# A change to a kernel

A Trainium2 kernel in raw Bass. Each change is traced through the code before it is run; then its result is given, and at the end why.

## The inputs

From the reference program:

~~~python
kernel_name = 'mk_seq_preln_d1_jaxref_r8_bb5e73'
~~~

The reference program's inputs, by name, type and shape:

~~~text
L0_attn_x: float32 [4, 1024, 128]
L0_attn_Wp: float32 [128, 128]
L0_attn_bp: float32 [128]
L0_attn_Wq: float32 [128, 128]
L0_attn_bq: float32 [128]
L0_attn_Wk: float32 [128, 128]
L0_attn_bk: float32 [128]
L0_attn_Wv: float32 [128, 128]
L0_attn_bv: float32 [128]
L0_attn_Wo: float32 [128, 128]
L0_attn_bo: float32 [128]
L0_ffn_shared_w1: float32 [512, 128]
L0_ffn_shared_b1: float32 [512]
L0_ffn_shared_w2: float32 [128, 512]
L0_ffn_shared_b2: float32 [128]
L0_ffn_router_w: float32 [8, 128]
L0_ffn_router_b: float32 [8]
L0_ffn_spec_w1: float32 [8, 512, 128]
L0_ffn_spec_b1: float32 [8, 512]
L0_ffn_spec_w2: float32 [8, 128, 512]
L0_ffn_spec_b2: float32 [8, 128]
~~~

## The kernel

This version passes the check below. Parts that the changes do not touch are left out, as marked.

~~~python
import concourse.bass as bass
from concourse import mybir
from contextlib import ExitStack
P = 128
BATCHES, SEQ, D = 4, 1024, 128
TOKENS = BATCHES * SEQ
HEADS = 16
HEAD_DIM = D // HEADS
NEIGH = 3
FF = 512
FC = FF // P
EXPERTS = 8
EPS = 1e-5
TB = SEQ // P
TILES = TOKENS // P
GROUPS = P // HEADS
GT = SEQ // GROUPS
SLOT = 512
SJ = SLOT // P
# ... lines 20 to 23 left out
SLOT_TILES = 2 * TOKENS // SLOT + EXPERTS - 1
PAD_TOKEN = 4 * TOKENS
SH_TILES = TOKENS // SLOT
def preln_local_attention_moe(nc, x, attn_w, bo, sw1_t, sb1, sw2_t, sb2, rb,
                              ew1_t, ew2_t, eb, out):
    fp32, fp32r = mybir.dt.float32, mybir.dt.float32r
    bf16, int32 = mybir.dt.bfloat16, mybir.dt.int32
    ALU = mybir.AluOpType
    ACT = mybir.ActivationFunctionType
    X = mybir.AxisListType.X
# ... lines 34 to 36 left out
    with ExitStack() as ctx:
        def sb(name, shape, dt=fp32):
            return ctx.enter_context(nc.sbuf_tensor(name, shape, dt))
        def sem(name):
            return ctx.enter_context(nc.semaphore(name))
        bank = [ctx.enter_context(nc.psum_tensor(f"bank{i}", [P, 512], fp32)) for i in range(8)]
        ident = sb("ident", [P, P])
        score_mask = sb("score_mask", [P, 2 * P - HEADS])
        expand = sb("expand", [P, GROUPS, P], fp32r)
        before = sb("before", [P, P], bf16)
# ... lines 47 to 54 left out
        at = [0]
# ... lines 56 to 65 left out
        x_all = sb("x_all", [P, TILES, D])
# ... lines 67 to 75 left out
        b_tile = sb("b_tile", [P, SLOT_TILES, FC + 1])
        sb1_sb = sb("sb1_sb", [P, FC])
        sb2_sb = sb("sb2_sb", [P, 1])
        raw = [sb(f"raw{i}", [P, FF]) for i in range(2)]
# ... lines 80 to 87 left out
        at = [0]
# ... lines 89 to 96 left out
        q_sb = piece(SEQ)
        k_sb = piece(SEQ + 2)
        v_sb = [piece(SEQ + 2) for _ in range(2)]
        prod = piece(NEIGH * SEQ).rearrange("p (n t) -> p n t", n=NEIGH)
# ... lines 101 to 103 left out
        at[0] = 0
# ... lines 105 to 110 left out
        passed_n = piece(SLOT_TILES * EXPERTS).rearrange("p (s e) -> p s e", e=EXPERTS)
        at[0] = 0
        y_back = [piece(2 * 4 * D).rearrange("p (t kd) -> p t kd", t=4) for _ in range(TILES // 4)]
        warm = sb("warm", [P, 8])
        st = sb("st", [P, TB, 6])
        mv = sb("mv", [P, TILES, 2])
        rstd = sb("rstd", [P, TILES])
        shift = sb("shift", [P, TILES])
        st2 = sb("st2", [P, TB, 6])
        mv2 = sb("mv2", [P, TB, 2])
# ... lines 121 to 127 left out
        p_hi = sb("p_hi", [P, NEIGH, GT], fp32r)
        p_lo = sb("p_lo", [P, NEIGH, GT], fp32r)
# ... lines 130 to 144 left out
        slot_expert = sb("slot_expert", [P, SLOT_TILES])
# ... lines 146 to 153 left out
        SH_OUT = 7
        scores_at = bank[2][:, 0:NEIGH * GT]
# ... lines 156 to 161 left out
        x_in = [sem(f"x_in{b}") for b in range(BATCHES)]
        w_in = sem("w_in")
        bias_in = sem("bias_in")
        raw_in = [sem(f"raw_in{i}") for i in range(2)]
        raw_hi = sem("raw_hi")
        raw_lo = sem("raw_lo")
        const_ready = sem("const_ready")
        pool_step, dve_step = sem("pool_step"), sem("dve_step")
# ... lines 170 to 172 left out
        stat1, norm1 = sem("stat1"), sem("norm1")
# ... lines 174 to 177 left out
        prod_done = sem("prod_done")
# ... lines 179 to 182 left out
        spread = sem("spread")
        weighted_v = sem("weighted_v")
        pow1, shift1_done = sem("pow1"), sem("shift1_done")
        pad_ready = sem("pad_ready")
        y_ready = sem("y_ready")
        resid = sem("resid")
# ... lines 189 to 197 left out
        scattered = [sem(f"scattered{c}") for c in range(BATCHES)]
        ends_known = sem("ends_known")
        tables = sem("tables")
        biases = sem("biases")
# ... lines 202 to 229 left out
            def link(ins):
                n[0] += 1
                ins.then_inc(signal, 1)
                eng.wait_ge(signal, n[0])
            return link
        def wait(eng, signal, value):
            if not isinstance(value, int) or value > 0:
                eng.wait_ge(signal, value)
        def steady(eng, first, last, step):
            assert first % 2 == 0 and (last - first) % 2 == 1
            with eng.Fori(0, (last - first + 1) // 2) as pair:
                for par in range(2):
                    step(eng, pair * 2 + (first + par), par, pair + first // 2)
        def pipeline(eng, tiles, ahead, behind, step, done=0):
            first, last = behind + behind % 2, tiles - 1 - ahead
            if (last - first) % 2 == 0:
                last -= 1
            for i in range(done - ahead, first):
                step(eng, i, i % 2, i // 2)
            steady(eng, first, last, step)
            for i in range(last + 1, tiles + behind):
                step(eng, i, i % 2, i // 2)
        def runs(i, back, tiles):
            return not isinstance(i, int) or 0 <= i - back < tiles
# ... lines 254 to 261 stand in the diff
            return weighted if c < BATCHES - 1 or half == 0 else prod_as_weighted
        def shared_tiles(b):
            return range((b - 2) * SEQ // SLOT, (b - 1) * SEQ // SLOT) if b >= 2 else ()
        SH_FIRST_LEFT = (BATCHES - 2) * SEQ // SLOT
        SH_ROOMY = SH_FIRST_LEFT + 1
        def sh_bank(i, c):
            return bank[c % 2] if i < SH_ROOMY else bank[(0, 1, 3, 4)[c]]
        def sh_hidden(i, c):
            return raw[c % 2][:, :] if i < SH_ROOMY else h_sb[:, c, :]
        def sh_yt(i):
            return raw[0][:, :] if i < SH_ROOMY else yt[i % 2]
        def sh_chunk_before(i, c):
            return FC * i + c - (1 if i < SH_ROOMY else c if i == SH_ROOMY else 3)
        def raw_piece(n):
            if n < 2:
                src, dst = (sw1_t, sw2_t)[n], sw
                e = None
            else:
                e = (n - 2) // 2
                src, dst = (ew1_t, ew2_t)[n % 2][e], w_all[:, e]
            dst = sw[:, :, :] if e is None else w_all[:, e, :, :]
            return src, dst[:, 2 * (n % 2), :], dst[:, 2 * (n % 2) + 1, :]
        @block.sync
        def _(sp):
            for b in range(BATCHES):
                sp.dma_start(x_all[:, b * TB:(b + 1) * TB, :],
                             x[b].rearrange("(t p) d -> p t d", p=P)).then_inc(x_in[b], 16)
                if b == 0:
                    sp.wait_ge(x_in[0], 16)
            for n in range(WEIGHT_PIECES):
                wait(sp, raw_lo, n - 1)
                src = raw_piece(n)[0]
                if n % 2:
                    sp.dma_start(raw[n % 2][:, :].rearrange("p (c d) -> p c d", c=FC),
                                 src.rearrange("(c p) d -> p c d", p=P)).then_inc(raw_in[n % 2], 16)
                else:
                    sp.dma_start(raw[n % 2][:, :], src).then_inc(raw_in[n % 2], 16)
# ... lines 299 to 307 left out
            sp.wait_ge(raw_lo, WEIGHT_PIECES)
            sp.wait_ge(sh.up, FC * SH_TILES)
            def load_weights(sp, i, par, half, layer):
                k = i + 1
                if runs(i, -1, SLOT_TILES):
                    e = sp.value_load(slot_w[0:1, bass.ds(k, 1)], min_val=0, max_val=EXPERTS - 1)
                    wait(sp, (ex.up, ex.down)[layer], FC * (k - 1))
# ... lines 315 to 318 left out
            def load_rows(sp, i, par, half):
                k = i + 2
                if runs(i, -2, SLOT_TILES):
                    wait(sp, ex.tin, k - 1)
                    wait(sp, ex.idx, k - 1)
# ... lines 324 to 343 left out
            for g in range(TILES // 4):
                sp.wait_ge(summed, g + 1)
                sp.dma_start(out_view(g), x_all[:, g * 4:(g + 1) * 4, :]).then_inc(out_done, 16)
            sp.wait_ge(out_done, 16 * (TILES // 4))
        @block.gpsimd
        def _(pool):
# ... lines 350 to 356 left out
            def add_bo(b):
                pool.wait_ge(norm1, b + 1)
                pool.wait_ge(w_in, W_LOADS)
                xb = x_all[:, b * TB:(b + 1) * TB, :]
                g.tensor_tensor(xb, xb, bo_bc[:, :].unsqueeze(1).to_broadcast([P, TB, D]), ALU.add)\
                    .then_inc(bo_added, 1)
# ... lines 363 to 368 stand in the diff
            def scale1(b):
                cols = slice(b * TB, (b + 1) * TB)
                pool.wait_ge(stat1, b + 1)
                link(g.tensor_scalar_add(rstd[:, cols], mv[:, cols, 1], EPS))
                g.tensor_tensor(rstd[:, cols], rstd[:, cols], half_neg[:, cols], ALU.pow).then_inc(pow1, 1)
            def products(b):
# ... lines 375 to 382 stand in the diff
                                 base=HEAD_DIM * (P - HEADS), pattern=[[-HEAD_DIM, 2 * P - HEADS]],
                                 channel_multiplier=1))
            link(g.affine_select(out=score_mask[:, :], in_=score_mask[:, :], compare_op=ALU.is_ge, fill=0.0,
                                 base=HEAD_DIM - 1 - HEAD_DIM * (P - HEADS),
                                 pattern=[[HEAD_DIM, 2 * P - HEADS]], channel_multiplier=-1))
            link(g.memset(expand_raw[:, :], 0.0))
            link(g.affine_select(out=expand_raw[:, :], in_=expand_raw[:, :], compare_op=ALU.not_equal,
                                 fill=1.0, base=0, pattern=[[-HEADS, GROUPS], [-1, HEADS], [0, HEAD_DIM]],
                                 channel_multiplier=1))
            link(g.tensor_copy(expand[:, :, :].rearrange("p g d -> p (g d)"), expand_raw[:, :]))
# ... lines 393 to 399 left out
            link(g.tensor_copy(base[:, :], region_start[:, :]))
            link(g.iota(slot_no[:, :], pattern=[[1, SLOT_TILES]], base=0, channel_multiplier=0,
                        allow_small_or_imprecise_dtypes=True))
# ... lines 403 to 409 stand in the diff
                if POOL_PRODUCTS <= b < BATCHES:
                    products(b)
                for _ in range(PIECES_AT[b]):
                    split_weights(next(pieces))
                if b >= 2:
# ... lines 415 to 417 left out
                    link(g.iota(rows[c % 2][:, :, D:D + 1], pattern=[[2 * P, TB], [0, 1]], base=2 * c * SEQ,
# ... lines 419 to 421 left out
                    if c == BATCHES - 1:
                        link(g.memset(pad_rows, 0.0))
                        link(g.memset(pad_rows[:, :, D:D + 1], float(PAD_TOKEN)))
                        g.memset(pad_rows[:, :, D + 1:D + 2], -1.0).then_inc(pad_ready, 1)
# ... lines 426 to 432 left out
            def put_tile(pool, i, par, half):
                k = i - 2
                if runs(i, 2, SLOT_TILES):
                    wait(pool, ex.y_out[par], (half - 1) * 16 * SJ)
                    pool.wait_ge(ex.idx, k + 1)
                    g.tensor_copy(y_row[par][:, :], y_rows[:, bass.ds(k * SJ, SJ)]).then_inc(ex.row, 1)
# ... lines 439 to 447 left out
            for g4 in range(TILES // 4):
                pool.wait_ge(scaled, g4 + 1)
                pool.wait_ge(second_in, g4 + 1)
                part = x_all[:, g4 * 4:(g4 + 1) * 4, :]
                g.tensor_tensor(part, y_back[g4][:, :, D:2 * D], part, ALU.add).then_inc(summed, 1)
        @block.scalar
        def _(act):
            a = nc.scalar
            act.dma_start(attn_sb[:, :], attn_w).then_inc(w_in, 16)
            act.dma_start(bo_bc[:, :], bo.rearrange("(a n) -> a n", a=1).to_broadcast([P, D])).then_inc(w_in, 16)
            act.dma_start(rb_bc[:, :], rb.rearrange("(a n) -> a n", a=1).to_broadcast([P, EXPERTS])).then_inc(w_in, 16)
# ... lines 459 to 461 left out
            def transposed2(act, a, c):
                if 0 <= c < BATCHES:
                    for j in range(2):
                        act.wait_ge(t2_ready, 2 * c + j + 1)
                        a.activation(xt_hi[:, c * SEQ + j * 512:c * SEQ + (j + 1) * 512], bank[5 + j][:, :],
                                     ACT.Copy).then_inc(xt_hi_done, 1)
# ... lines 468 to 474 stand in the diff
                    last = a.activation(dst[:, t, 0:D], x_all[:, b * TB + t, :], ACT.Identity,
                                        bias=sh[:, src_tile + t:src_tile + t + 1],
                                        scale=r[:, src_tile + t:src_tile + t + 1])
                last.then_inc(done, 1)
            def norm1_batch(b):
                wait(act, proj_ready, 8 * (b - 1) + 2 if b else 0)
                act.wait_ge(shift1_done, b + 1)
                norm(b, b * TB, rstd, shift, xn, norm1)
            def load_function(function):
                col = warm_uses[0]
                warm_uses[0] += 1
                a.activation(warm[:, col:col + 1], mv[:, 0, 0:1], function)
            warm_uses = [0]
            def shared_gelu(i):
                for c in range(FC):
                    n = FC * i + c
                    act.wait_ge(sh.up, n + 1)
                    if i != SH_ROOMY:
                        wait(act, sh.h_lo, sh_chunk_before(i, c))
                    if c == 0 and i < SH_ROOMY:
                        act.wait_ge(raw_lo, WEIGHT_PIECES)
                        wait(act, sh.tout, i)
                    bias = sb1_sb[:, c:c + 1]
                    a.activation(sh_hidden(i, c), sh_bank(i, c)[:, :], ACT.Gelu_apprx_tanh, bias=bias)
                    wait(act, sh.down, n - FC + 1)
                    a.activation(h_hi[:, c, :], sh_bank(i, c)[:, :], ACT.Gelu_apprx_tanh, bias=bias)\
                        .then_inc(sh.gelu, 1)
            def shared_out(i):
                act.wait_ge(sh.down, FC * (i + 1))
                wait(act, sh.tout, i - 1)
                a.activation(sh_yt(i), bank[SH_OUT][:, :], ACT.Identity, bias=sb2_sb[:, 0:1]).then_inc(sh.yt, 1)
            norm1_batch(0)
            act.wait_ge(comb_ready, 1)
            a.activation(wcomb[:, :], bank[0][:, 0:3 * D], ACT.Copy).then_inc(comb_w, 1)
            def evacuate(b, j):
# ... lines 510 to 512 left out
                if which == 0:
                    a.activation(dst, bank[j % 2][:, :], ACT.Copy).then_inc(proj_out, 1)
                else:
                    a.activation(dst, bank[j % 2][:, :], ACT.Identity, bias=bcomb[:, which - 1:which],
                                 scale=SCALE if which == 1 else 1.0).then_inc(proj_out, 1)
            def halo(b, buf, uses, done):
                act.wait_ge(proj_out, 8 * b + uses)
                a.activation(buf[:, 0:1], buf[:, SEQ:SEQ + 1], ACT.Copy)
                a.activation(buf[:, SEQ + 1:SEQ + 2], buf[:, 1:2], ACT.Copy).then_inc(done, 1)
            def exp_scores(c):
                act.wait_ge(shifted, c + 1)
                a.activation(soft[:, :, :], soft[:, :, :], ACT.Exp).then_inc(exps, 1)
            for b in range(BATCHES):
# ... lines 526 to 532 stand in the diff
                evacuate(b, 3)
                if b >= 1:
                    exp_scores(b - 1)
                evacuate(b, 4)
# ... lines 537 to 543 stand in the diff
                transposed2(act, a, b - 2)
                if b == 2:
                    act.wait_ge(bias_in, 16 * 3)
                for i in shared_tiles(b - 1)[1:]:
# ... lines 548 to 552 left out
                if b + 1 < BATCHES:
                    norm1_batch(b + 1)
                for i in shared_tiles(b)[:1]:
                    shared_out(i)
                for i in shared_tiles(b)[1:]:
# ... lines 558 to 565 stand in the diff
                shared_out(i - 1)
                shared_gelu(i)
                if i == SH_FIRST_LEFT:
                    transposed2(act, a, BATCHES - 1)
            shared_out(SH_TILES - 1)
            def slot_act(act, i, par, half):
                ph, tiles = ex, SLOT_TILES
                if runs(i, -1, tiles):
                    k = i + 1
                    act.wait_ge(ph.tin, k + 1)
                    wait(act, ph.up, FC * (k - 1))
                    a.activation(xs_hi[1 - par], bank[TIN][:, :], ACT.Copy).then_inc(ph.xs_hi, 1)
                if runs(i, 0, tiles):
                    for c in range(FC):
                        act.wait_ge(ph.up, FC * i + c + 1)
                        wait(act, ph.h_lo, FC * (i - 1) + c + 1)
                        if c in ACT_HIGH:
                            wait(act, ph.down, FC * (i - 1) + c + 1)
                        bias = b_tile[:, bass.ds(i, 1), c:c + 1].rearrange("p a b -> p (a b)")
                        last = a.activation(h_sb[:, c, :], bank[c][:, :], ACT.Gelu_apprx_tanh, bias=bias)
                        if c in ACT_HIGH:
                            last = a.activation(h_hi[:, c, :], bank[c][:, :], ACT.Gelu_apprx_tanh, bias=bias)
                        last.then_inc(ph.gelu, 1)
                if runs(i, 2, tiles):
                    k = i - 2
                    act.wait_ge(ph.tout, k + 1)
                    wait(act, ph.y_out[par], (half - 1) * 16 * SJ)
                    a.activation(y_sb[par], bank[TOUT][:, :].rearrange("p (j d) -> p j d", j=SJ), ACT.Copy)\
                        .then_inc(ph.y, 1)
                if runs(i, 1, tiles):
                    k = i - 1
                    act.wait_ge(ph.down, FC * i)
                    wait(act, ph.tout, k - 1)
                    a.activation(yt[1 - par], bank[DOWN][:, :], ACT.Identity,
                                 bias=b_tile[:, bass.ds(k, 1), FC:FC + 1].rearrange("p a b -> p (a b)")).then_inc(ph.yt, 1)
            slot_act(act, -1, 1, -1)
            act.wait_ge(biases, 1)
            pipeline(act, SLOT_TILES, 1, 2, slot_act, done=1)
            a.activation(gap[:, :], gap[:, :], ACT.Exp).then_inc(gap_exp, 1)
            act.wait_ge(gates, 1)
            for g in range(TILES // 4):
                act.wait_ge(y_in[g], 16)
                for t in range(4):
                    first = y_back[g][:, t, D:2 * D]
                    last = a.activation(first, first, ACT.Copy, scale=gate1[:, g * 4 + t:g * 4 + t + 1])
                last.then_inc(scaled, 1)
        @block.vector
# ... lines 613 to 632 stand in the diff
                v.scalar_tensor_tensor(shift[:, cols], mv[:, cols, 0], -1.0, rstd[:, cols], ALU.mult, ALU.mult)\
                    .then_inc(shift1_done, 1)
            stats1_batch(0)
            shift1(0)
            dve.wait_ge(comb_ready, 1)
            link(v.tensor_tensor(bcomb[:, :], bank[1][:, 0:3], bqkv_sb, ALU.add))
            v.tensor_scalar(bcomb[:, 0:1], bcomb[:, 0:1], SCALE, None, ALU.mult).then_inc(comb_b, 1)
            link(v.tensor_copy(rw_parts[:, 0, :], rw_sb))
            v.tensor_tensor(rw_parts[:, 1, :], rw_sb, rw_parts[:, 0, :].bitcast(fp32), ALU.subtract)\
                .then_inc(rw_split, 1)
# ... lines 643 to 650 stand in the diff
                s = scores_at.rearrange("p (n t) -> p n t", n=NEIGH)
                link(v.tensor_reduce(top[:, :], s.rearrange("p n t -> p t n"), X, ALU.max))
                v.tensor_tensor(soft[:, :, :], s, top[:, :].unsqueeze(1).to_broadcast([P, NEIGH, GT]),
                                ALU.subtract).then_inc(shifted, 1)
            def softmax(c):
                dve.wait_ge(exps, c + 1)
                link(v.tensor_reduce(inv[:, :], soft[:, :, :].rearrange("p n t -> p t n"), X, ALU.add))
                link(v.reciprocal(inv[:, :], inv[:, :]))
                v.tensor_tensor(soft[:, :, :], soft[:, :, :], inv[:, :].unsqueeze(1).to_broadcast([P, NEIGH, GT]),
                                ALU.mult).then_inc(probs, 1)
                dve.wait_ge(probs_hi, c + 1)
                v.tensor_tensor(p_lo[:, :, :], soft[:, :, :], p_hi[:, :, :].bitcast(fp32), ALU.subtract)\
                    .then_inc(probs_lo, 1)
            def products(b):
# ... lines 665 to 692 stand in the diff
                link(v.tensor_single_scalar(guess[:, :], rstd2[:, :].bitcast(int32), 1, ALU.arith_shift_right))
                link(v.tensor_scalar(rstd2[:, :].bitcast(int32), guess[:, :], -1.0, float(0x5f3759df),
                                     ALU.mult, ALU.add))
                for _ in range(3):
                    link(v.tensor_tensor(square[:, :], rstd2[:, :], rstd2[:, :], ALU.mult))
                    link(v.tensor_tensor(square[:, :], square[:, :], neg_half[:, :], ALU.mult))
                    link(v.scalar_tensor_tensor(rstd2[:, :], square[:, :], 1.5, rstd2[:, :], ALU.add, ALU.mult))
                link(v.scalar_tensor_tensor(shift2[:, :], mv2[:, :, 0], -1.0, rstd2[:, :], ALU.mult, ALU.mult))
                if c >= 2:
                    dve.wait_ge(scattered[c - 2], 16 * 2 * TB)
                    dve.wait_ge(t2_ready, 2 * (c - 1))
                for t in range(TB):
                    last = v.tensor_scalar(rows[c % 2][:, t, 0:D], x_all[:, c * TB + t, :], rstd2[:, t:t + 1],
                                           shift2[:, t:t + 1], ALU.mult, ALU.add)
                last.then_inc(norm2, 1)
                dve.wait_ge(norm2, c + 1)
# ... lines 709 to 716 left out
            def choose(c):
# ... lines 718 to 731 left out
                v.tensor_tensor(either[:, :, :], sel1[:, :, :], sel2[:, :, :], ALU.add).then_inc(chosen, 1)
                v.tensor_tensor(gap[:, c * TB:(c + 1) * TB], m2[:, :], m1[:, :], ALU.subtract).then_inc(gap_ready, 1)
            def place(c):
# ... lines 735 to 740 left out
                with nc.allow_low_precision(reason="row numbers are small integers"):
                    link(v.tensor_reduce(pos1[:, tiles], sel1[:, :, :], X, ALU.add))
                    v.tensor_reduce(pos2[:, tiles], sel2[:, :, :], X, ALU.add).then_inc(routed, 1)
                dve.wait_ge(routed, c + 1)
            def shared_split(i, chunks=range(FC)):
                for c in chunks:
                    n = FC * i + c
                    dve.wait_ge(sh.gelu, n + 1)
                    wait(dve, sh.down, n - FC + 1)
                    v.tensor_tensor(h_lo[:, c, :], sh_hidden(i, c), h_hi[:, c, :].bitcast(fp32),
                                    ALU.subtract).then_inc(sh.h_lo, 1)
            def shared_add(i):
                dve.wait_ge(sh.tout, i + 1)
                part = x_all[:, i * SJ:(i + 1) * SJ, :]
                v.tensor_tensor(part, bank[SH_OUT][:, :].rearrange("p (j d) -> p j d", j=SJ), part,
                                ALU.add).then_inc(sh.y, 1)
# ... lines 757 to 759 left out
            def slot_tables():
# ... lines 761 to 772 left out
                link(v.tensor_reduce(n_passed[:, :], passed_n, X, ALU.add))
                link(v.tensor_tensor(n_passed[:, :], slot_no[:, :], n_passed[:, :], ALU.subtract))
                link(v.tensor_scalar(row_of[:, :], slot_expert[:, :], float(REGION), None, ALU.mult))
                link(v.scalar_tensor_tensor(row_f[:, :], n_passed[:, :], float(SLOT), row_of[:, :],
                                            ALU.mult, ALU.add))
                link(v.tensor_scalar(slot_row[:, :], row_f[:, :], float(PAD_ROW), None, ALU.min))
                v.tensor_scalar(slot_w[:, :], slot_expert[:, :], float(EXPERTS - 1), None, ALU.min)\
                    .then_inc(tables, 1)
            def slot_biases():
                dve.wait_ge(bias_in, 16 * 3)
                link(v.tensor_tensor(passed, region_start[:, :].unsqueeze(1).to_broadcast(full),
                                     row_of[:, :].unsqueeze(2).to_broadcast(full), ALU.is_equal))
                for part in range(FC + 1):
                    link(v.tensor_tensor(passed_n, passed, b_all[:, :, part].unsqueeze(1).to_broadcast(full),
# ... lines 787 to 793 stand in the diff
                    shared_split(i, (2, 3))
                if b >= 1:
# ... lines 796 to 801 stand in the diff
                    weigh(b - 1, 0)
                if b >= 2:
                    choose(b - 2)
                for i in shared_tiles(b - 1)[1:]:
                    shared_add(i)
                for i in shared_tiles(b)[:1]:
                    shared_split(i)
                if b >= 2:
# ... lines 810 to 838 stand in the diff
            shared_add(SH_FIRST_LEFT)
            place(b)
            expert_ends()
            for i in range(SH_FIRST_LEFT + 1, SH_TILES):
# ... lines 843 to 851 stand in the diff
                    k, kpar = i + 1, 1 - par
                    dve.wait_ge(ph.rows_in[kpar], (half + par + 1) * 16)
                    v.scalar_tensor_tensor(y_rows[:, bass.ds(k * SJ, SJ)], xs[kpar][:, :, D + 1],
                                           slot_expert[:, bass.ds(k, 1)], xs[kpar][:, :, D],
                                           ALU.is_equal, ALU.add).then_inc(ph.idx, 1)
                    dve.wait_ge(ph.xs_hi, k + 1)
                    v.tensor_tensor(xs_lo[kpar], bank[TIN][:, :], xs_hi[kpar].bitcast(fp32),
                                    ALU.subtract).then_inc(ph.xs_lo, 1)
                if runs(i, 0, tiles):
                    for c in range(FC):
                        dve.wait_ge(ph.gelu, FC * i + c + 1)
                        wait(dve, ph.down, FC * (i - 1) + c + 1)
                        if c not in ACT_HIGH:
                            v.tensor_copy(h_hi[:, c, :], h_sb[:, c, :]).then_inc(ph.h_hi, 1)
                            dve.wait_ge(ph.h_hi, (FC - len(ACT_HIGH)) * i + c // 2 + 1)
                        v.tensor_tensor(h_lo[:, c, :], h_sb[:, c, :], h_hi[:, c, :].bitcast(fp32),
                                        ALU.subtract).then_inc(ph.h_lo, 1)
# ... lines 869 to 872 left out
            v.tensor_tensor(gate2[:, :], gate1[:, :], gap[:, :], ALU.mult).then_inc(gates, 1)
# ... lines 874 to 882 left out
        def _(pe):
# ... lines 884 to 889 left out
            def project(b, uses):
                for j in uses:
                    use = 8 * b + j
                    wait(pe, proj_out, use - 1)
                    wait(pe, sh.gelu, FC * sum(len(shared_tiles(o)) for o in range(b)) if j < 2 else 0)
                    to = bank[use % 2]
                    if j < 2:
# ... lines 897 to 899 left out
                        for t in range(4):
                            last = m.transpose(to[:, t * D:(t + 1) * D], xn[:, 4 * j + t, :], ident[:, :])
                    else:
                        if j == 2:
                            pe.wait_ge(comb_w, 1)
                            pe.wait_ge(proj_out, 8 * b + 2)
                        w = (j - 2) // 2
                        last = m.matmul(to[:, :], wcomb[:, w * D:(w + 1) * D], xnt[:, (j % 2) * 512:(j % 2 + 1) * 512],
# ... lines 908 to 934 stand in the diff
                        last = m.matmul(bank[5 + half][:, t * D:(t + 1) * D], weighted_at(c, half)[:, n, t * P:(t + 1) * P],
                                        wo_sb, start=(n == 0), stop=(n == NEIGH - 1))
                last.then_inc(y_ready, 1)
            def transpose2(c):
                pe.wait_ge(norm2, c + 1)
                pe.wait_ge(resid, 2 * (c + 1))
                for j in range(2):
                    for t in range(4):
                        last = m.transpose(bank[5 + j][:, t * D:(t + 1) * D], rows[c % 2][:, 4 * j + t, 0:D], ident[:, :])
                    last.then_inc(t2_ready, 1)
            def router(c):
                pe.wait_ge(xt_lo_done, 2 * (c + 1))
                pe.wait_ge(rw_split, 1)
                wait(pe, routed, c)
                for t in range(TB):
                    cols = slice((c * TB + t) * P, (c * TB + t + 1) * P)
                    to = logits_at[:, t, :, :]
                    m.matmul(to[:, :, :], xt_hi[:, cols], rw_parts[:, :, :], start=True, stop=False)
                    last = m.matmul(to[:, 0, :], xt_lo[:, cols], rw_parts[:, 0, :], start=False, stop=True)
                last.then_inc(logits, 1)
            def rank(c):
                pe.wait_ge(chosen, c + 1)
                to = ranks_at
                m.matmul(to, before[:, :], either[:, :, :], start=True, stop=False, skip_group_check=True)
                for back in range(1, TB):
                    m.matmul(to[:, back:, :], ones_bf[:, :], either[:, 0:TB - back, :], start=False,
                             stop=(back == TB - 1), skip_group_check=True)
                for t in range(TB):
# ... lines 963 to 976 stand in the diff
                    m.matmul(to, w[:, 0, :], xt_lo[:, cols], start=False, stop=False)
                    m.matmul(to, w[:, 1, :], xt_hi[:, cols], start=False, stop=True).then_inc(sh.up, 1)
            def shared_down(i):
                wait(pe, sh.y, i)
                for c in range(FC):
                    pe.wait_ge(sh.h_lo, FC * i + c + 1)
                    to, w = bank[SH_OUT][:, :], sw[:, :, c * P:(c + 1) * P]
                    m.matmul(to, w[:, 2, :], h_hi[:, c, :], start=(c == 0), stop=False)
                    m.matmul(to, w[:, 2, :], h_lo[:, c, :], start=False, stop=False)
                    m.matmul(to, w[:, 3, :], h_hi[:, c, :], start=False, stop=(c == FC - 1)).then_inc(sh.down, 1)
            def shared_back(i):
                pe.wait_ge(sh.yt, i + 1)
                for j in range(SJ):
                    last = m.transpose(bank[SH_OUT][:, j * P:(j + 1) * P], sh_yt(i)[:, j * P:(j + 1) * P], ident[:, :])
                last.then_inc(sh.tout, 1)
            for b in range(BATCHES):
# ... lines 993 to 995 left out
                for i in shared_tiles(b - 1)[1:]:
                    shared_down(i)
                if b >= 1:
                    spread_probs(b - 1, 0, (0, 1))
# ... lines 1000 to 1006 stand in the diff
                    shared_up(i)
                if b >= 2:
                    rank(b - 2)
                if b >= 1:
                    out_project(b - 1, 0)
                    spread_probs(b - 1, 1, (0, 1))
# ... lines 1013 to 1019 stand in the diff
                for i in shared_tiles(b)[1:]:
                    shared_up(i)
# ... lines 1022 to 1035 stand in the diff
            router(b)
            shared_back(SH_FIRST_LEFT)
            for i in range(SH_ROOMY, SH_TILES):
                shared_up(i)
                if i == SH_ROOMY:
                    rank(b)
                else:
                    shared_back(i - 1)
                shared_down(i)
            shared_back(SH_TILES - 1)
            def slot_pe(pe, i, par, half):
                ph, tiles = ex, SLOT_TILES
                if runs(i, -1, tiles):
                    k, kpar = i + 1, 1 - par
                    pe.wait_ge(ph.rows_in[kpar], (half + par + 1) * 16)
                    wait(pe, ph.xs_lo, k)
# ... lines 1052 to 1054 left out
                if runs(i, 0, tiles):
                    w, hi, lo = stage[par], xs_hi[par], xs_lo[par]
                    pe.wait_ge(ph.w_in[0][par], (half + 1) * 16)
                    pe.wait_ge(ph.xs_lo, i + 1)
                    for c in range(FC):
                        wait(pe, ph.gelu, FC * (i - 1) + c + 1)
# ... lines 1061 to 1063 left out
                        m.matmul(bank[c][:, :], w_lo, hi, start=False, stop=True).then_inc(ph.up, 1)
                if runs(i, 2, tiles):
                    pe.wait_ge(ph.yt, i - 1)
                    wait(pe, ph.y, i - 2)
# ... lines 1068 to 1070 left out
                if runs(i, 1, tiles):
                    k = i - 1
                    w = stage[1 - par]
                    pe.wait_ge(ph.w_in[1][1 - par], (half + par) * 16)
                    wait(pe, ph.yt, k)
                    for c in range(FC):
                        pe.wait_ge(ph.h_lo, FC * k + c + 1)
# ... lines 1078 to 1084 left out
def kernel(**inputs):
# ... lines 1086 to 1090 left out
    chunks = lambda a: np.ascontiguousarray(a.reshape(a.shape[:-1] + (-1, P)).swapaxes(-1, -2))
# ... lines 1092 to 1115 left out
~~~

## The check

Each version is built for the chip and then run in the instruction-level simulator with its race detector on. The run must end, and the outputs must be finite and agree with the reference within bounds. A version can fail by a data race, a semaphore race, a deadlock, NaN or inf, wrong values, a read of memory that it has not written, or a refusal by the build. The simulator fills memory that was never written with NaN and refuses most reads of bytes that still belong to an earlier tile.

## Change 1, to the kernel above

~~~diff
--- before.py
+++ after.py
@@ -254,8 +254,13 @@
         ACT_HIGH = (1, 3)
         WEIGHT_PIECES = 2 * (EXPERTS + 1)
         POOL_PRODUCTS = 1
-        PIECES_AT = [6, 12] + [0] * BATCHES
-        LAST = 2 * NEIGH * (BATCHES - 1)
+        DVE_PIECES = (4, 4)
+        PIECES_AT = [4, 6] + [0] * BATCHES
+        HALF_GROUPS = GROUPS // 2
+        LAST = GROUPS * (BATCHES - 1)
+        def neighbours_of(buf, first, n):
+            at = buf[:, first:first + n]
+            return bass.AP(tensor=at.tensor, offset=at.offset, ap=[list(at.ap[0]), [1, NEIGH], [1, n]])
         def spread_at(use):
             return bank[3 + use % 2] if use < LAST else bank[(3, 4, 0, 1)[(use - LAST) % 4]]
         def weighted_at(c, half):
@@ -363,6 +368,7 @@
             def split_weights(n):
                 _, hi, lo = raw_piece(n)
                 pool.wait_ge(raw_in[n % 2], 16 * (n // 2 + 1))
+                pool.wait_ge(raw_lo, n)
                 g.tensor_tensor(hi, raw[n % 2][:, :], one[:, :].to_broadcast([P, FF]), ALU.mult).then_inc(raw_hi, 1)
                 pool.wait_ge(raw_hi, n + 1)
                 g.tensor_tensor(lo, raw[n % 2][:, :], hi.bitcast(fp32), ALU.subtract).then_inc(raw_lo, 1)
@@ -375,8 +381,8 @@
                 pool.wait_ge(proj_out, 8 * b + 6)
                 pool.wait_ge(halo_k, b + 1)
                 pool.wait_ge(scores, b)
-                for n in range(NEIGH):
-                    g.tensor_tensor(prod[:, n, :], q_sb, k_sb[:, n:n + SEQ], ALU.mult).then_inc(prod_done, 1)
+                g.tensor_tensor(prod, q_sb.unsqueeze(1).to_broadcast([P, NEIGH, SEQ]), neighbours_of(k_sb, 0, SEQ),
+                                ALU.mult).then_inc(prod_done, 1)
             scale1(0)
             link(g.memset(score_mask[:, :], 1.0))
             link(g.affine_select(out=score_mask[:, :], in_=score_mask[:, :], compare_op=ALU.is_ge, fill=0.0,
@@ -403,7 +409,7 @@
             g.memset(ends[:, :, :], 0.0).then_inc(const_ready, 1)
             for b in range(1, BATCHES):
                 scale1(b)
-            pieces = iter(range(WEIGHT_PIECES))
+            pieces = iter(range(sum(DVE_PIECES), WEIGHT_PIECES))
             for b in range(BATCHES + 2):
                 if b < BATCHES:
                     add_bo(b)
@@ -468,7 +474,7 @@
             def probs_high(act, a, c):
                 if 0 <= c < BATCHES:
                     act.wait_ge(probs, c + 1)
-                    wait(act, spread, 2 * NEIGH * c)
+                    wait(act, spread, GROUPS * c)
                     a.activation(p_hi[:, :, :], soft[:, :, :], ACT.Copy).then_inc(probs_hi, 1)
             def norm(b, src_tile, r, sh, dst, done):
                 for t in range(TB):
@@ -526,7 +532,7 @@
                 wait(act, y_ready, 2 * (b - 1))
                 evacuate(b, 0)
                 evacuate(b, 1)
-                wait(act, prod_done, NEIGH * b)
+                wait(act, prod_done, b)
                 if b == 0:
                     act.wait_ge(comb_b, 1)
                 evacuate(b, 2)
@@ -537,7 +543,7 @@
                 evacuate(b, 5)
                 halo(b, k_sb, 6, halo_k)
                 probs_high(act, a, b - 1)
-                wait(act, weighted_v, 2 * NEIGH * (b - 1))
+                wait(act, weighted_v, GROUPS * (b - 1))
                 evacuate(b, 6)
                 evacuate(b, 7)
                 halo(b, v_sb[b % 2], 8, halo_v)
@@ -558,8 +564,8 @@
                     shared_gelu(i)
                 if b >= 2:
                     load_function(ACT.Exp)
+            exp_scores(BATCHES - 1)
             transposed2(act, a, BATCHES - 2)
-            exp_scores(BATCHES - 1)
             probs_high(act, a, BATCHES - 1)
             load_function(ACT.Gelu_apprx_tanh)
             for i in range(SH_FIRST_LEFT, SH_TILES):
@@ -613,20 +619,15 @@
         def _(dve):
             v = nc.vector
             link = chain(dve, dve_step)
-            def stats(b, buf, out_mv, done):
+            def stats1_batch(b):
+                dve.wait_ge(x_in[b], 16)
                 for t in range(TB):
-                    last = v.bn_stats(buf[:, t, :], x_all[:, b * TB + t, :])
+                    last = v.bn_stats(st[:, t, :], x_all[:, b * TB + t, :])
                 link(last)
                 for t in range(TB):
-                    last = v.bn_aggr(out_mv[:, t, :], buf[:, t, :])
-                if done is None:
-                    link(last)
-                else:
-                    last.then_inc(done, 1)
-                    dve.wait_ge(done, b + 1)
-            def stats1_batch(b):
-                dve.wait_ge(x_in[b], 16)
-                stats(b, st, mv[:, b * TB:(b + 1) * TB, :], stat1)
+                    last = v.bn_aggr(mv[:, b * TB + t, :], st[:, t, :])
+                last.then_inc(stat1, 1)
+                dve.wait_ge(stat1, b + 1)
             def shift1(b):
                 cols = slice(b * TB, (b + 1) * TB)
                 dve.wait_ge(pow1, b + 1)
@@ -643,8 +644,6 @@
             for b in range(1, BATCHES):
                 stats1_batch(b)
             dve.wait_ge(const_ready, 1)
-            for b in range(1, BATCHES):
-                shift1(b)
             def softmax_shift(c):
                 dve.wait_ge(scores, c + 1)
                 wait(dve, probs_lo, c)
@@ -665,28 +664,33 @@
                 dve.wait_ge(proj_out, 8 * b + 6)
                 dve.wait_ge(halo_k, b + 1)
                 wait(dve, scores, b)
-                for n in range(NEIGH):
-                    v.tensor_tensor(prod[:, n, :], q_sb, k_sb[:, n:n + SEQ], ALU.mult).then_inc(prod_done, 1)
+                v.tensor_tensor(prod, q_sb.unsqueeze(1).to_broadcast([P, NEIGH, SEQ]), neighbours_of(k_sb, 0, SEQ),
+                                ALU.mult).then_inc(prod_done, 1)
             def weigh(c, half):
                 dve.wait_ge(halo_v, c + 1)
-                for n in range(NEIGH):
-                    use = (2 * c + half) * NEIGH + n
+                for k in range(HALF_GROUPS):
+                    use = GROUPS * c + HALF_GROUPS * half + k
                     dve.wait_ge(spread, use + 1)
                     if c < BATCHES - 1 or half == 0:
                         wait(dve, y_ready, 2 * c + half)
-                    v.tensor_tensor(weighted_at(c, half)[:, n, :], spread_at(use)[:, :],
-                                    v_sb[c % 2][:, n + half * 512:n + (half + 1) * 512], ALU.mult)\
+                    v.tensor_tensor(weighted_at(c, half)[:, :, k * GT:(k + 1) * GT],
+                                    spread_at(use)[:, 0:NEIGH * GT].rearrange("p (n t) -> p n t", n=NEIGH),
+                                    neighbours_of(v_sb[c % 2], (HALF_GROUPS * half + k) * GT, GT), ALU.mult)\
                         .then_inc(weighted_v, 1)
-            def residual(c):
+            def residual(c, j):
                 dve.wait_ge(bo_added, c + 1)
-                for j in range(2):
-                    dve.wait_ge(y_ready, 2 * c + j + 1)
-                    part = x_all[:, c * TB + 4 * j:c * TB + 4 * j + 4, :]
-                    v.tensor_tensor(part, bank[5 + j][:, :].rearrange("p (t d) -> p t d", d=D), part, ALU.add)\
-                        .then_inc(resid, 1)
-                dve.wait_ge(resid, 2 * (c + 1))
-            def stats2(c):
-                stats(c, st2, mv2, None)
+                dve.wait_ge(y_ready, 2 * c + j + 1)
+                part = x_all[:, c * TB + 4 * j:c * TB + 4 * j + 4, :]
+                v.tensor_tensor(part, bank[5 + j][:, :].rearrange("p (t d) -> p t d", d=D), part, ALU.add)\
+                    .then_inc(resid, 1)
+                dve.wait_ge(resid, 2 * c + j + 1)
+                for t in range(4 * j, 4 * j + 4):
+                    last = v.bn_stats(st2[:, t, :], x_all[:, c * TB + t, :])
+                if j == 1:
+                    link(last)
+                    for t in range(TB):
+                        last = v.bn_aggr(mv2[:, t, :], st2[:, t, :])
+                    link(last)
             def norm2_batch(c):
                 link(v.tensor_scalar(rstd2[:, :], mv2[:, :, 1], EPS, None, ALU.add))
                 link(v.tensor_scalar(neg_half[:, :], rstd2[:, :], -0.5, None, ALU.mult))
@@ -787,7 +791,18 @@
                                          ALU.mult))
                     link(v.tensor_reduce(b_tile[:, :, part], passed_n, X, ALU.add))
                 v.tensor_copy(slot_expert[:, :], slot_expert[:, :]).then_inc(biases, 1)
+            for b in range(1, BATCHES):
+                shift1(b)
+            def split_weights(n):
+                _, hi, lo = raw_piece(n)
+                dve.wait_ge(raw_in[n % 2], 16 * (n // 2 + 1))
+                v.tensor_copy(hi, raw[n % 2][:, :]).then_inc(raw_hi, 1)
+                dve.wait_ge(raw_hi, n + 1)
+                v.tensor_tensor(lo, raw[n % 2][:, :], hi.bitcast(fp32), ALU.subtract).then_inc(raw_lo, 1)
             for b in range(BATCHES):
+                if b == 0:
+                    for n in range(DVE_PIECES[0]):
+                        split_weights(n)
                 if b >= 1:
                     softmax_shift(b - 1)
                 for i in shared_tiles(b - 1)[1:]:
@@ -796,6 +811,9 @@
                     softmax(b - 1)
                 if b < POOL_PRODUCTS:
                     products(b)
+                if b == 0:
+                    for n in range(DVE_PIECES[0], sum(DVE_PIECES)):
+                        split_weights(n)
                 if b >= 2:
                     transposed2(b - 2)
                 if b >= 1:
@@ -810,29 +828,27 @@
                     place(b - 2)
                 if b >= 1:
                     weigh(b - 1, 1)
-                    residual(b - 1)
-                    stats2(b - 1)
-                if b == BATCHES - 1:
-                    norm2_batch(b - 1)
+                    residual(b - 1, 0)
+                    residual(b - 1, 1)
                 for i in shared_tiles(b)[1:]:
                     shared_split(i, (0, 1))
-                if 1 <= b < BATCHES - 1:
+                if b >= 1:
                     norm2_batch(b - 1)
                 for i in shared_tiles(b)[:1]:
                     shared_add(i)
             b = BATCHES - 1
             softmax_shift(b)
+            shared_split(SH_FIRST_LEFT - 1, (2, 3))
             transposed2(b - 1)
-            shared_split(SH_FIRST_LEFT - 1, (2, 3))
             softmax(b)
             weigh(b, 0)
             weigh(b, 1)
+            shared_add(SH_FIRST_LEFT - 1)
+            residual(b, 0)
             choose(b - 1)
-            residual(b)
+            residual(b, 1)
             place(b - 1)
-            stats2(b)
             norm2_batch(b)
-            shared_add(SH_FIRST_LEFT - 1)
             shared_split(SH_FIRST_LEFT)
             transposed2(b)
             choose(b)
@@ -843,9 +859,10 @@
                 shared_split(i)
                 if i == SH_FIRST_LEFT + 1:
                     slot_tables()
-                shared_add(i)
-                if i == SH_FIRST_LEFT + 1:
-                    slot_biases()
+                if i > SH_ROOMY:
+                    shared_add(i - 1)
+            shared_add(SH_TILES - 1)
+            slot_biases()
             def slot_dve(dve, i, par, half):
                 ph, tiles = ex, SLOT_TILES
                 if runs(i, -1, tiles):
@@ -908,27 +925,24 @@
                                         start=True, stop=True)
                     last.then_inc(proj_ready, 1)
             def score(b):
-                pe.wait_ge(prod_done, NEIGH * (b + 1))
+                pe.wait_ge(prod_done, b + 1)
                 wait(pe, shifted, b)
-                for n in range(NEIGH):
-                    for grp in range(GROUPS):
-                        off = P - HEADS - HEADS * grp
-                        last = m.matmul(scores_at[:, n * GT:(n + 1) * GT], score_mask[:, off:off + P],
-                                        prod[:, n, grp * GT:(grp + 1) * GT], start=(grp == 0), stop=(grp == GROUPS - 1))
+                for grp in range(GROUPS):
+                    off = P - HEADS - HEADS * grp
+                    last = m.matmul(scores_at, score_mask[:, off:off + P], prod[:, :, grp * GT:(grp + 1) * GT],
+                                    start=(grp == 0), stop=(grp == GROUPS - 1))
                 last.then_inc(scores, 1)
-            def spread_probs(c, half, neighbours=range(NEIGH)):
+            def spread_probs(c, half, groups=range(HALF_GROUPS)):
                 pe.wait_ge(probs_lo, c + 1)
-                for n in neighbours:
-                    use = (2 * c + half) * NEIGH + n
-                    wait(pe, weighted_v, use - 1 if c < BATCHES - 1 else min(use - 1, 2 * NEIGH * c + max(0, use - 2 * NEIGH * c - 3)))
-                    for k in range(4):
-                        to = spread_at(use)[:, k * GT:(k + 1) * GT]
-                        mask = expand[:, 4 * half + k, :]
-                        m.matmul(to, mask, p_hi[:, n, :], start=True, stop=False)
-                        last = m.matmul(to, mask, p_lo[:, n, :], start=False, stop=True)
-                    last.then_inc(spread, 1)
+                for k in groups:
+                    use = GROUPS * c + HALF_GROUPS * half + k
+                    wait(pe, weighted_v, use - 1 if use < LAST else max(LAST, use - 3))
+                    to = spread_at(use)[:, 0:NEIGH * GT]
+                    mask = expand[:, HALF_GROUPS * half + k, :]
+                    m.matmul(to, mask, p_hi[:, :, :], start=True, stop=False)
+                    m.matmul(to, mask, p_lo[:, :, :], start=False, stop=True).then_inc(spread, 1)
             def out_project(c, half):
-                pe.wait_ge(weighted_v, (2 * c + half + 1) * NEIGH)
+                pe.wait_ge(weighted_v, (2 * c + half + 1) * HALF_GROUPS)
                 wait(pe, xt_lo_done, 2 * (c - 1) + half + 1 if c else 0)
                 for t in range(4):
                     for n in range(NEIGH):
@@ -963,14 +977,14 @@
                     last = m.matmul(counts_at, ones_bf[:, :], either[:, t, :],
                                     start=(t == 0), stop=(t == TB - 1), skip_group_check=True)
                 last.then_inc(ranks, 1)
-            def shared_up(i):
+            def shared_up(i, chunks=range(FC)):
                 pe.wait_ge(xt_lo_done, i + 1)
                 if i == 0:
                     pe.wait_ge(raw_lo, 2)
                 b = i * SLOT // SEQ + 2
                 pe.wait_ge(proj_out, 8 * min(b + 1, BATCHES))
                 cols = slice(i * SLOT, (i + 1) * SLOT)
-                for c in range(FC):
+                for c in chunks:
                     wait(pe, sh.gelu, sh_chunk_before(i, c))
                     to, w = sh_bank(i, c)[:, :], sw[:, :, c * P:(c + 1) * P]
                     m.matmul(to, w[:, 0, :], xt_hi[:, cols], start=True, stop=False)
@@ -1000,7 +1014,7 @@
                 if b >= 2:
                     router(b - 2)
                 if b >= 1:
-                    spread_probs(b - 1, 0, (2,))
+                    spread_probs(b - 1, 0, (2, 3))
                 for i in shared_tiles(b - 1)[1:]:
                     shared_back(i)
                 for i in shared_tiles(b)[:1]:
@@ -1013,7 +1027,7 @@
                 for i in shared_tiles(b)[:1]:
                     shared_down(i)
                 if b >= 1:
-                    spread_probs(b - 1, 1, (2,))
+                    spread_probs(b - 1, 1, (2, 3))
                     out_project(b - 1, 1)
                 for i in shared_tiles(b)[:1]:
                     shared_back(i)
@@ -1022,14 +1036,14 @@
                 score(b)
             b = BATCHES - 1
             transpose2(b - 1)
+            shared_down(SH_FIRST_LEFT - 1)
             router(b - 1)
+            shared_back(SH_FIRST_LEFT - 1)
             for half in range(2):
                 spread_probs(b, half)
             for half in range(2):
                 out_project(b, half)
             rank(b - 1)
-            shared_down(SH_FIRST_LEFT - 1)
-            shared_back(SH_FIRST_LEFT - 1)
             shared_up(SH_FIRST_LEFT)
             transpose2(b)
             shared_down(SH_FIRST_LEFT)
~~~

### Trace

1. The hunks in order.
 - Constants: `DVE_PIECES`, `PIECES_AT`, `LAST = 24`, `HALF_GROUPS = 4`, and the overlapping view `neighbours_of`.
 - Pool: `split_weights` gains a `raw_lo` wait. `products` becomes one instruction, with `prod_done` +1 per batch. `pieces` starts at 8.
 - Activation: thresholds on `spread`, `prod_done` and `weighted_v` change, and `exp_scores(3)` moves ahead of `transposed2(2)`.
 - Vector: stats helpers are inlined, `shift1` moves, `weigh` goes by group, `residual(c, j)` absorbs the second stats, a second `split_weights` appears, and the loop, tail and shared-add orders change.
 - PE: `score` and `spread_probs` use 384-column matmuls, `out_project` has a new threshold, and `shared_down(3)`/`shared_back(3)` move earlier.

2. Weight pieces, `raw_hi`/`raw_lo`. Vector does pieces 0–3 and 4–7; Pool does 4+6 = 10, pieces 8–17, so 18 in all, equal to `WEIGHT_PIECES`. Can the two engines' increments mix? Pool's first piece waits `raw_lo` ≥ 8, which only Vector's eight increments can supply. Each of Vector's lo instructions follows `dve.wait_ge(raw_hi, n + 1)`, so `raw_hi` is 8 by then, and Pool's wait for 9 needs its own increment. Sync loads piece n after `raw_lo` ≥ n-1: piece 8 waits for 7, so piece 6 has left `raw[0]`. For piece 8, `raw_in[0]` ≥ 80 needs five loads. No wait can be met by a wrong increment.

3. Does this split deadlock? Vector pieces 4–7 follow `products(0)`, which needs `proj_out` 6 and `halo_k` 1 from Activation. Those need `norm1`, `comb_w` and `comb_b`, all before Vector's loop. Pool's `scale1` calls all precede its loop, so Vector's `shift1(1..3)` can finish. Pool may sit at `raw_lo` 8 meanwhile, and nothing in Vector's first trip needs later Pool work. Vector waits `const_ready` before any piece, so Pool's constant setup has ended too.

4. `products`. `q_sb` is broadcast to [128,3,1024]; `neighbours_of(k_sb, 0, SEQ)` steps [1,3],[1,1024] from column 0 and reaches column 1025 of 1026. Partitions stay in dim 0, as the Trainium skill's SBUF page demands. `halo_k` and `proj_out` 8b+6 cover those columns; `scores` ≥ b covers the overwrite of `prod`. Activation waits `prod_done` ≥ b before q is replaced: batch 1 needs 1, given by batch 0's single increment. `score` waits b+1. Pool's batch-1 increment follows `scores` 1, hence Vector's. The counts agree.

5. `score`. Eight matmuls per batch fill `bank[2]` columns 0–383 with rhs [128,3,128]. The output column is n·128+t, as `softmax_shift` reads it. `start` falls on group 0 and `stop` on group 7, one group over all columns, inside one 2 KiB bank. The output operand is 2-D and the moving one 3-D with equal counts; no printed line tells whether the builder compares dimensions here, so this stays a small uncertainty.

6. `spread_probs` banks. Use 2 (bank 3) waits `weighted_v` 1, meaning use 0 was consumed; use 23 waits 22, covering use 21. Use 24 waits 24; 26 and 27 take banks 0 and 1 under `weighted_v` 24; use 28 waits 25, freeing bank 3 from use 24; use 31 waits 28, freeing bank 1 from use 27. Are banks 0 and 1 still held by shared tile 3? PE now runs `shared_down(3)` first, waiting `sh.h_lo` 16, behind `sh.gelu` 16, which follows both Activation reads. `shared_up(4)` comes after `out_project(3, 1)`, which waits `weighted_v` 32. Closed both ways.

7. `weigh`. Group k of half h multiplies spread [n,t] by v at (4h+k)·128+n+t. For h=1, k=3 the last column is 896+2+127 = 1025, inside v. It writes `weighted[:, n, k*128:(k+1)*128]`, matching token order. One input is PSUM and the other SBUF, within the skill's one-PSUM-input rule. `out_project` needs 4, 8, …, 32. Activation's v wait of 8(b-1) means batch b-2 has been consumed, the last user of that v buffer. `p_hi` waits `spread` 8c, and `p_lo` follows `probs_hi`.

8. PE and Vector inside the loop. Use 8c+6 waits `weighted_v` 8c+5, the first group of `weigh(c, 1)`. Vector reaches it after `place(b-2)`, whose rank PE has already issued, and after `shared_split`, whose gelu precedes. At b=3, `shared_split(3, (0, 1))` now precedes `norm2_batch(2)`: gelu 14 needs `sh.up` 14 and `sh.h_lo` at most 12, neither needing `norm2` 3, as PE's `transpose2(2)` comes after the loop.

9. `residual`. Half 0 waits `resid` 2c+1 before `bn_stats` of tiles 0–3, half 1 waits 2c+2 before tiles 4–7. The aggregation follows a `link` on the last stats instruction, on a queue the skill calls strict FIFO; the following `link` covers `mv2`. `choose(2)`, between the halves in the tail, names neither `st2` nor `mv2` in its printed lines, though most of it is left out. `norm2_batch(2)` has already consumed the old `mv2`.

10. Tail cycle? Vector: `softmax_shift(3)`, split (2,3), `transposed2(2)`, `softmax(3)`. Activation: exp waits `shifted` 4, then `transposed2(2)` waits `t2_ready` 6 from PE's first tail call, then `probs_high(3)`, then `shared_out(3)`. PE: `shared_down(3)` needs the split, `router(2)` needs `transposed2`, and `shared_back(3)` needs `sh.yt` 4 from Activation, obtainable once `softmax(3)` raised `probs`. Spreads follow. `shared_add(3)` waits `sh.tout` 4, already issued; `residual(3, 0)` needs `out_project(3, 0)`; `choose(2)` precedes PE's `rank(2)`; `residual(3, 1)` needs `out_project(3, 1)`, ahead of that rank. No cycle.

11. Shared adds. Trips: i=5 split 5; i=6 split 6, add 5; i=7 split 7, add 6; then add 7. Split 6 needs `sh.down` up to 24 (tile 5) and `gelu` 28. Activation's gelu for tile 6 needs `sh.h_lo` 21–24. PE does up 6 and back 5, then down 6 waits `sh.y` 6 from add 5, after split 6. That order resolves. Tiles 6 and 7 alter batch 3's `x_all` rows after `norm2_batch(3)`.

12. `slot_biases` moves after the last add. Its only visible waiter is `act.wait_ge(biases, 1)`, after the first slot trip. Its scratch pieces are placed partly in lines left out; `passed_n` shares the arena with `y_back`, which loads only at the end. Nothing printed shows an overlap with the slot loads.

13. Weighing: every new count and order closes in the printed lines. The riskiest new access is PE's spread into banks 0 and 1 while shared tile 3 drains; `pe.wait_ge(sh.h_lo, FC * i + c + 1)` in the moved `shared_down` closes it. The residue is the builder's acceptance of the overlapping view and the 2-D/3-D matmul. The forecast is a pass.

Verdict before the run: it passes the check (chance of passing: 83 in 100).

### Result

The version failed with a data race.

~~~text
RaceCondition: Single-core race (core 0)
READ(slot_expert) without proper synchronization with prior op WRITE(slot_expert) which is DVE instruction #471, but this READ is only synchronized with DVE instructions through #470.
Prior Instruction I-2508 : DVE TensorCopy wait:S[dve_step]>=185 out=[dt.float32@slot_expert_set:[[23, 128], [1, 23]]] in=[dt.float32@slot_expert_set:[[23, 128], [1, 23]]]  update:S[biases]++1
Current Instruction I-2510 : DVE TensorScalarPtr wait:S[ex_rows_in0]>=16 out=[dt.int32@y_rows_set:[[92, 128], [1, 4]]] in=[dt.float32@arena_set+4225:[[9734, 128], [130, 4]], dt.float32@slot_expert_set:[[23, 128], [1, 1]], dt.float32@arena_set+4224:[[9734, 128], [130, 4]]] op0=AluOpType.is_equal reverse0=False op1=AluOpType.add reverse1=False apply_transpose=False is_tensor_scalar_addr=False is_scalar_tensor_tensor=True is_tensor_tensor_scan=False negate_second_output=False  update:S[ex_idx]++1
~~~

## Trying a fix

The message names Vector's closing copy in `slot_biases`, I-2508, which writes `slot_expert` and raises `biases`. The reader is I-2510, the first `scalar_tensor_tensor` of `slot_dve`. It waits only for `ex_rows_in0` 16; Vector's sync reaches #470 (the copy itself waits `dve_step` 185), and the copy is #471. Before the change, `slot_biases` ran in trip 5. The `h_lo` increments of `shared_split(6)` followed it, PE waited for them, and `shared_add(6)` waited for PE's `sh.tout`, so Vector had learned of the copy. Moving `slot_biases()` behind `shared_add(SH_TILES - 1)` removed that round trip. Queue order does not cover a read after a write. Vector must wait for `biases` itself; doing so beside the copy keeps the new order. Other printed writes in `slot_biases` are linked.

~~~diff
--- before.py
+++ after.py
@@ -792,4 +792,5 @@
                     link(v.tensor_reduce(b_tile[:, :, part], passed_n, X, ALU.add))
                 v.tensor_copy(slot_expert[:, :], slot_expert[:, :]).then_inc(biases, 1)
+                dve.wait_ge(biases, 1)
             for b in range(1, BATCHES):
                 shift1(b)
~~~

The copy raises `biases` to 1 on completion, so Vector's wait puts every slot read of `slot_expert` after #471. It depends on nothing later and cannot deadlock; Activation's wait for 1 is unchanged. The remaining risk is scratch behind `passed`, partly in left-out lines: it might share arena bytes with slot tiles written while the moved `slot_biases` runs. The run had already loaded rows and reported no such clash, so a pass is likely. Chance of passing: 86 in 100.

The patched version passed the check.

The pass confirms that Vector's wait for `biases` closes the reported race, and that no second fault shows in this check; the patched version was not run on a chip. The patch keeps the whole change and supplies the order that the checker missed. It only quiets the check: the copy rewrites `slot_expert` with its own values, so the program computes the same with or without the wait. The same wait could stand after the `slot_biases()` call. The forecast's worry about scratch behind `passed` guessed at left-out lines.

## Why change 1 failed

Rule, from the message and the Trainium skill's VectorE page: a read after a write on one engine needs a wait or an explicit drain, as queue order does not suffice. A wait that another engine meets does not by itself order Vector.

Before the change, the shared tiles that followed `slot_biases()` supplied the order: Vector's later increments passed through other engines, whose answers Vector waited for before `slot_dve`.

On a chip the copy writes back the bits it read, so a stale read returns the same value. By the code, only the checker objects; not run on a chip.

The trace in hindsight. Step 12 fell short at: "Its only visible waiter is `act.wait_ge(biases, 1)`, after the first slot trip." That is true, but it is the clue to the fault. The step looked at who waits and at scratch space, and never listed the reads of `slot_expert`, nor the new neighbour on Vector.

The printed code held both: the in-place `tensor_copy`, and in `slot_dve` the wait `dve.wait_ge(ph.rows_in[kpar], (half + par + 1) * 16)` followed by `slot_expert[:, bass.ds(k, 1)]`. Step 1 also left the move of `slot_biases()` unnamed, under "shared-add orders change". Step 13's "every new count and order closes in the printed lines" was false at the same place. The riskiest new access was that read, not PE's spread.

Step 9 leaned on "a queue the skill calls strict FIFO"; the VectorE page says that the drain does not make a read after a write on the same engine safe. The links quoted there carry the order, and neither run names a fault there.

To carry over. When a block moves to just before another block on the same engine, check its last write against the next block's first reads. Look for a semaphore round trip that the old position supplied and the new one lacks, even when the write changes no value.
